# A change to a kernel

A Trainium2 kernel in raw Bass. Each change is traced through the code before it is run; then its result is given, and at the end why.

## The inputs

From the reference program:

~~~python
kernel_name = 'mk_lm_tower_d1_tok_ids768_r4_e2d473'
~~~

The reference program's inputs, by name, type and shape:

~~~text
x: int32 [16, 256]
L0_tok_emb: float32 [8000, 192]
L0_tok_Wq: float32 [192, 768]
L0_tok_bq: float32 [768]
L0_tok_Wk: float32 [192, 768]
L0_tok_bk: float32 [768]
L0_tok_Wv: float32 [192, 768]
L0_tok_bv: float32 [768]
L0_tok_Wo: float32 [768, 192]
L0_tok_bo: float32 [192]
L0_tok_W1: float32 [192, 768]
L0_tok_b1: float32 [768]
L0_tok_W2: float32 [768, 192]
L0_tok_b2: float32 [192]
L0_tok_ln1_w: float32 [256, 192]
L0_tok_ln1_b: float32 [256, 192]
L0_tok_ln2_w: float32 [256, 192]
L0_tok_ln2_b: float32 [256, 192]
L0_attn_Wq: float32 [192, 192]
L0_attn_bq: float32 [192]
L0_attn_Wk: float32 [192, 192]
L0_attn_bk: float32 [192]
L0_attn_Wv: float32 [192, 192]
L0_attn_bv: float32 [192]
L0_attn_Wpk: float32 [192, 192]
L0_attn_bpk: float32 [192]
L0_attn_Wpv: float32 [192, 192]
L0_attn_bpv: float32 [192]
L0_ffn_ln1_g: float32 [192]
L0_ffn_ln1_b: float32 [192]
L0_ffn_qkv_w: float32 [192, 576]
L0_ffn_qkv_b: float32 [576]
L0_ffn_proj_w: float32 [192, 192]
L0_ffn_proj_b: float32 [192]
L0_ffn_ln2_g: float32 [192]
L0_ffn_ln2_b: float32 [192]
L0_ffn_gate_w: float32 [192, 8]
L0_ffn_w1: float32 [8, 192, 768]
L0_ffn_b1: float32 [8, 768]
L0_ffn_w2: float32 [8, 768, 192]
L0_ffn_b2: float32 [8, 192]
~~~

## The kernel

This version passes the check below. Parts that the changes do not touch are left out, as marked.

~~~python
import concourse.bass as bass
from concourse import mybir
from contextlib import ExitStack
P = 128
B, S, D, H = 16, 256, 192, 768
V = 8000
C = 96
CK = (C, C + 1)
NT = S // P
HC = H // P
HEADS, HD = 12, 16
NJ = 3
NE = 8
CHUNK = 32
# ... lines 15 to 28 stand in the diff
            "S0b", "S0a", "m0", "E0b", "E0a", "S1b", "o0", "S1a", "m1", "E1b", "E1a", "S2b", "o1", "S2a", "m2", "E2b", "E2a",
            "o2", "proj", "x2T", "logit", "rank"]
ACT_STEPS = ["yT", "v1", "p1", "y1T", "gelu", "hT", "v2", "pv", "e2", "wT",
             "xT", "v3", "qk1", "P0b", "P0a", "P1b", "P1a", "P2b", "P2a", "x2T"]
POOL_STEPS = ["idx", "r1", "r2", "r3", "r4", "r5", "base"]
DVE_STEPS = ["y", "q1", "max1", "p1T", "rr", "R1", "bs1", "mv1", "sq1", "st1", "nv1", "ve1", "z1", "y1",
             "R2", "bs2", "mv2", "sq2", "st2", "nv2", "ve2", "z2", "y2",
             "bs3", "mv3", "ve3", "h", "ph", "q2", "prod", "sc", "t1", "nm", "mr1", "t2", "mr2", "sel", "w",
             "den", "rden", "real", "u", "hn", "bs4", "mv4", "ve4", "x3", "qk0", "qk2",
# ... lines 38 to 44 stand in the diff
        "proj", "x2", "x2T", "logit", "rank"]
TURNS = (["xT", "y", "qk", "yT", "S0b", "q1", "S0a", "s1", "m0", "E0", "p1T", "S1b", "a1", "o0", "stat1", "S1a", "y1", "y1T",
          "m1", "E1", "f", "S2b", "stat2", "o1", "y2", "h", "S2a", "h_ph", "m2", "E2", "q2", "o2", "s2", "topk1", "proj",
          "topk2", "x2", "w", "x2T", "logit", "sum", "rank", "x3"])
class At:
    def __init__(self, names):
        self.names, self.next = names, {s: 0 for s in SLOTS}
# ... lines 52 to 57 left out
def block_kernel(nc, A, out):
    f32, i32, u32 = mybir.dt.float32, mybir.dt.int32, mybir.dt.uint32
# ... lines 60 to 63 left out
    with ctx:
        def sb(name, shape, dt=f32):
            return ctx.enter_context(nc.sbuf_tensor(name, shape, dt))
        def two(name, shape, dt=f32):
            return [sb(f"{name}_{s}", shape, dt) for s in SLOTS]
        def sem(name):
            return ctx.enter_context(nc.semaphore(name))
        const = sb("const", [P, sum(CONSTS.values())])
        K, at = {}, 0
# ... lines 73 to 75 left out
        ident = K["ident"]
# ... lines 77 to 84 left out
        e_w1, e_w2, e_b1, e_b2 = ([arena[:, e_at[h_][i]:e_at[h_][i + 1]] for h_ in range(2)] for i in range(4))
        bo_row, b2_row = sb("bo_row", [C + 1, D]), sb("b2_row", [C + 1, D])
        a_wq, a_wk, a_wpk = (sb(f"a_{x}", [C, 2, D + 1]) for x in ("wq", "wk", "wpk"))
        m_qk1, m_qk2, m_qpk = (sb(f"m_{x}", [C + 1, 2, D + 1]) for x in ("qk1", "qk2", "qpk"))
        m_vo, m_ff = sb("m_vo", [C + 1, 2, D]), sb("m_ff", [C + 1, 2, D])
        w_v2, w_pv = sb("w_v2", [C + 1, 2, D]), sb("w_pv", [C + 1, 2, D])
        w_qk = sb("w_qk", [C + 1, 2, 2 * NJ * P])
        w_v3 = sb("w_v3", [C + 1, 2, D])
        w_proj = sb("w_proj", [P, NJ, D])
        w_gate = sb("w_gate", [C, 2, NE])
        ln1w, ln1b, ln2w, ln2b = (sb(f"ln{x}", [P, NT * D]) for x in ("1w", "1b", "2w", "2b"))
        affine = sb("affine", [C, 2, 4])
# ... lines 97 to 109 stand in the diff
        keys = [early[s][:, 0:NJ * 4 * S].rearrange("p (j i n) -> p j i n", j=NJ, i=4) for s in SLOTS]
        pP, pT = ([early[s][:, (2 * k) * S:(2 * k + 2) * S].rearrange("p (t n) -> p t n", t=NT) for s in SLOTS] for k in range(2))
        pr, qT = ([early[s][0:C + 1, (2 * k) * S:(2 * k + 2) * S].rearrange("p (c n) -> p c n", c=2) for s in SLOTS]
                  for k in range(2, 4))
        sc, sr = ([early[s][:, 8 * S + k * 3 * P:8 * S + (k + 1) * 3 * P] for s in SLOTS] for k in range(2))
        g_f = [early[s][:, 8 * S + 6 * P:] for s in SLOTS]
        vv, pv = two("vv", [P, NT, D]), two("pv", [P, NT, D])
        queries = two("queries", [P, NJ, S])
        vx = two("vx", [P, NT, HEADS, 32])
        prob = two("prob", [P, NT, 4, S])
        mb = two("mb", [P, NT, P])
        sh = two("sh", [P, S])
        on = two("on", [P, NJ, S])
        sm = two("sm", [P, 96])
        top = two("top", [P, 2 * NT, 8])
        ix = two("ix", [P, NT, 8], u32)
        oh = two("oh", [P, 2, NT, NE])
        rk = two("rk", [P, 2, NT, NE])
        lg = two("lg", [P, NT, NE])
        cnt = two("cnt", [P, NT, NE])
# ... lines 130 to 146 stand in the diff
        consts_loaded = sem("consts_loaded")
        tower_loaded = sem("tower_loaded")
        fold_mm = sem("fold_products_in_psum")
        fold_cp = sem("fold_products_copied")
        pool_preset, dve_preset = sem("pool_preset"), sem("dve_preset")
        pe_done = [sem(f"pe_done_{s}") for s in SLOTS]
        act_done = [sem(f"act_done_{s}") for s in SLOTS]
        dve_done = [sem(f"dve_done_{s}") for s in SLOTS]
        pool_done = [sem(f"pool_done_{s}") for s in SLOTS]
        gathered = [sem(f"gathered_{s}") for s in SLOTS]
# ... lines 157 to 175 stand in the diff
                for par in range(2):
                    e = pair * 2 + par
                    count = eng.value_load(steps_of[0:1, bass.ds(e, 1)], min_val=1, max_val=B * S // STEP)
                    before = eng.value_load(steps_of[0:1, bass.ds(e + NE, 1)], min_val=0, max_val=MAX_STEPS - 1)
                    if first is not None:
                        first(par, e, before)
                    with eng.Fori(0, count) as t:
                        body(par, e, t, before + t)
        def total_steps(eng):
            return (eng.value_load(steps_of[0:1, NE - 1:NE], min_val=1, max_val=B * S // STEP)
                    + eng.value_load(steps_of[0:1, 2 * NE - 1:2 * NE], min_val=0, max_val=MAX_STEPS - 1))
        def staggered(eng, chain, now):
            running_chain, stage = {}, {}
            def half(late, early, n_late, n_early):
                if late is not None:
                    now[late] = n_late
                if early is not None:
                    now[early] = n_early
                    running_chain[early] = chain(early)
                    stage[early] = next(running_chain[early])
                for name in TURNS:
                    s = late if name in LATE else early
                    if s is not None and stage[s] == name:
                        stage[s] = next(running_chain[s], None)
            half(None, 0, None, 0)
            with eng.Fori(0, ROUNDS - 1) as n:
                half(0, 1, n, n)
# ... lines 203 to 208 stand in the diff
        rest = [(w_v2, "w_v2"), (w_pv, "w_pv"), (w_qk, "w_qk"), (w_v3, "w_v3"), (w_proj, "w_proj"), (w_gate, "w_gate"),
                (ln1w, "ln1w"), (ln1b, "ln1b"), (ln2w, "ln2w"), (ln2b, "ln2b"), (affine, "affine")]
        block = ctx.enter_context(nc.Block())
        @block.sync
        def _(sp):
            sp.dma_start(ids[:], A["ids"]).then_inc(consts_loaded, 16)
            sp.dma_start(const[:], A["const"]).then_inc(consts_loaded, 16)
            for dst, name in tower:
                if name in ("bo", "b2"):
                    sp.dma_start(dst[C:C + 1, :], A[name]).then_inc(tower_loaded, 16)
                else:
                    sp.dma_start(dst[:], A[name]).then_inc(tower_loaded, 16)
            for dst, name in rest:
                if name.startswith("w_") and name not in ("w_proj", "w_gate"):
                    sp.dma_start(dst[0:C, 0, :], A[name][0:C, :]).then_inc(loaded, 16)
                    sp.dma_start(dst[:, 1, :], A[name][C:2 * C + 1, :]).then_inc(loaded, 16)
# ... lines 225 to 253 stand in the diff
        def products(lhsT, rhs, n_chunks, width):
            for half in range(2):
                for k in range(n_chunks):
                    last = nc.tensor.matmul(ps[0][0:C + 1, half, 0:width],
# ... lines 258 to 263 left out
        def _(pe):
            pe.wait_ge(tower_loaded, 16 * len(tower))
            for k, (lhsT, rhs, n_chunks, width, _, _) in enumerate(folds):
# ... lines 267 to 269 left out
            pe.wait_ge(fold_cp, len(folds))
            pe.wait_ge(loaded, n_loaded)
            pe.wait_ge(consts_loaded, 32)
# ... lines 273 to 279 stand in the diff
                                                   v[:, t, c * C:(c + 1) * C], ident)
                return last
            def project_T(s, w, act, bank):
# ... lines 283 to 288 left out
            def project(s, w, act, bank, rows=CK, width=D):
# ... lines 290 to 295 left out
            now = {}
            def dve(s, name):
                pe.wait_ge(dve_done[s], dve_at.after(now[s], name))
            def act(s, name):
                pe.wait_ge(act_done[s], act_at.after(now[s], name))
            def chain(s):
# ... lines 302 to 306 left out
                project_T(s, m_qk1, xT, 1).then_inc(pe_done[s], pe_at.step(s, "q1"))
                project(s, m_vo, xT, 2).then_inc(pe_done[s], pe_at.step(s, "v1"))
# ... lines 309 to 338 left out
                project(s, m_ff, xT, 3).then_inc(pe_done[s], pe_at.step(s, "f"))
# ... lines 340 to 354 left out
                project_T(s, m_qk2, xT, 2).then_inc(pe_done[s], pe_at.step(s, "q2"))
                project_T(s, m_qpk, xT, 3).then_inc(pe_done[s], pe_at.step(s, "q3"))
                project(s, w_v2, xT, 0).then_inc(pe_done[s], pe_at.step(s, "v2"))
# ... lines 358 to 382 left out
                last.then_inc(pe_done[s], pe_at.step(s, "sum"))
                yield "xT"
                dve(s, "x3")
                transposes(s, h, 0).then_inc(pe_done[s], pe_at.step(s, "xT"))
                yield "qk"
                act(s, "xT")
                project(s, w_v3, xT, 0).then_inc(pe_done[s], pe_at.step(s, "v3"))
# ... lines 390 to 449 left out
                dve(s, "x2")
                transposes(s, x2, 0).then_inc(pe_done[s], pe_at.step(s, "x2T"))
                yield "logit"
                act(s, "x2T")
                project(s, w_gate, xT, 2, rows=(C, C), width=NE).then_inc(pe_done[s], pe_at.step(s, "logit"))
# ... lines 455 to 457 left out
                nc.tensor.matmul(r[:, 0:NE], K["before"], cnt[s][:, 0, :], start=True, stop=True)
                nc.tensor.matmul(r[:, NE:2 * NE], K["before"], cnt[s][:, 1, :], start=True, stop=False)
                nc.tensor.matmul(r[:, NE:2 * NE], K["ones"], cnt[s][:, 0, :], start=False, stop=True)
                nc.tensor.matmul(r[:, 2 * NE:3 * NE], K["ones"], cnt[s][:, 0, :], start=True, stop=False)
# ... lines 462 to 474 stand in the diff
            def weights(par, e, g):
                pe.wait_ge(e_loaded, e * 64 + 64)
                pe.sem_inc(pe_passed, 1)
            def step(par, e, t, g):
                def up(k):
                    w = e_w1[par][0:C, :].rearrange("p (c n) -> p c n", c=2)
                    for c in range(2):
                        last = nc.tensor.matmul(ps[0][:, k % 4, 0:STEP], w[:, c, k * P:(k + 1) * P], eT[0:C, c, :],
                                                start=(c == 0), stop=(c == 1))
                    last.then_inc(h_psum, 1)
                def down(k):
                    pe.wait_ge(h_ready, g * HC + (k + 1))
                    w = e_w2[par].rearrange("p (c n) -> p c n", c=HC)
                    for t_ in range(NT):
# ... lines 489 to 495 stand in the diff
                    if k == 1:
                        pe.wait_ge(y_ready, g + 1)
                    down(k - 1)
                pe.wait_ge(x_loaded, g * 16 + 32)
                turn()
                down(HC - 1).then_inc(y_psum, 1)
            each_step(pe, step, weights)
        @block.scalar
        def _(act):
            act.wait_ge(loaded, n_loaded)
            now = {}
            def pe(s, name):
                act.wait_ge(pe_done[s], pe_at.after(now[s], name))
            def dve(s, name):
                act.wait_ge(dve_done[s], dve_at.after(now[s], name))
            def copy_T(s, name):
                pe(s, name)
                nc.scalar.copy(xT[s][0:C, :, :], ps[s][0:C, 0, :]).then_inc(act_done[s], act_at.step(s, name))
# ... lines 514 to 519 left out
            def chain(s):
# ... lines 521 to 549 left out
                nc.scalar.activation(small(s, 7), small(s, 5), ACT.Exp, bias=small(s, 1)).then_inc(
# ... lines 551 to 565 left out
                for j in range(NJ):
                    yield f"E{j}"
                    for t in (1, 0):
                        part = f"{j}{'ab'[t]}"
                        pe(s, "E" + part)
                        nc.scalar.activation(prob[s][:, t, :, :].rearrange("p i n -> p (i n)"),
                                             ps[s][:, 2 * t:2 * t + 2, :].rearrange("p i n -> p (i n)"), ACT.Exp,
                                             scale=HD ** -0.5).then_inc(act_done[s], act_at.step(s, "P" + part))
                yield "x2T"
                affine_T(s, "x2T", 2)
            staggered(act, chain, now)
            for s in SLOTS:
                dve(s, "dg")
            nc.scalar.activation(logit_gap[:], logit_gap[:], ACT.Exp).then_inc(gap_exp, 1)
            def weights(par, e, g):
                act.wait_ge(e_loaded, e * 64 + 64)
            def step(par, e, t, g):
                for k in range(HC):
                    act.wait_ge(h_psum, g * HC + (k + 1))
# ... lines 585 to 597 stand in the diff
                    nc.gpsimd.indirect_dma_start(
                        out=emb[s][:, t, :], out_offset=None, in_=A["emb"],
                        in_offset=bass.IndirectOffsetOnAxis(ap=idx[s][:, t:t + 1].bitcast(u32), axis=0)).then_inc(gathered[s], 16)
            def load_expert(e, par):
                for dst, name in ((e_w1[par][0:C, :], "e_w1"), (e_w2[par], "e_w2"), (e_b1[par], "e_b1"), (e_b2[par], "e_b2")):
                    nc.gpsimd.dma_start(dst, A[name][bass.ds(e, 1), :, :].rearrange("e p n -> p (e n)")).then_inc(e_loaded, 16)
            pool.wait_ge(fold_cp, len(folds))
            for s in SLOTS:
                nc.gpsimd.tensor_copy(idx[s][:], ids[:, s * NT:(s + 1) * NT]).then_inc(pool_preset, 1)
# ... lines 607 to 612 stand in the diff
            def rsqrt(s, name, wait, at, width):
                dve(s, wait)
                nc.gpsimd.tensor_tensor(small(s, at + width, width), small(s, at, width), K["power"][:, 0:width],
                                        ALU.pow).then_inc(pool_done[s], pool_at.step(s, name))
            def chain(s):
                yield "y"
                dve(s, "y")
                nc.gpsimd.tensor_copy(idx[s][:], ids[:, bass.ds((now[s] + 1) * (2 * NT) + s * NT, NT)]).then_inc(
                    pool_done[s], pool_at.step(s, "idx"))
                pool.wait_ge(pool_done[s], pool_at.after(now[s], "idx"))
                pool.sem_inc(pool_passed, 1)
# ... lines 624 to 628 left out
                yield "y2"
                rsqrt(s, "r3", "ve3", 20, 2)
                yield "sum"
# ... lines 632 to 634 left out
                nc.gpsimd.tensor_tensor(base[:, bass.ds(now[s] * 2 + s, 1), :].rearrange("p b d -> p (b d)"), hn[s][:], x3[s][:],
                                        ALU.add).then_inc(pool_done[s], pool_at.step(s, "base"))
                yield "rank"
                dve(s, "slot")
                pool.sem_inc(pool_passed, 1)
                for k in range(2):
# ... lines 641 to 682 stand in the diff
                nc.vector.memset(xT[s][C:C + 1, :, :], 1.0)
                nc.vector.memset(phT[s][C:C + 1, :, :], 1.0)
                nc.vector.memset(small(s, 94), 0.0)
            dve.wait_ge(consts_loaded, 32)
            nc.vector.tensor_copy(running[:], K["region"]).then_inc(dve_preset, 1)
            for k, (_, _, _, width, dst, bias) in enumerate(folds):
                dve.wait_ge(fold_mm, k + 1)
                scale = float(D) ** -0.5 if k >= 3 else 1.0
                last = nc.vector.tensor_scalar(dst[:, :, 0:width], ps[0][0:C + 1, 0:2, 0:width], scale, None, ALU.mult)
                last.then_inc(fold_cp, 1)
                if bias is not None:
                    dve.wait_ge(fold_cp, k + 1)
                    nc.vector.tensor_tensor(dst[C:C + 1, 1, :], dst[C:C + 1, 1, :], bias[C:C + 1, :], ALU.add).then_inc(dve_preset, 1)
            dve.wait_ge(dve_preset, 3)
            dve.wait_ge(pool_preset, 1 + len(SLOTS))
            dve.wait_ge(loaded, n_loaded)
            now = {}
            def pe(s, name):
                dve.wait_ge(pe_done[s], pe_at.after(now[s], name))
            def act(s, name):
                dve.wait_ge(act_done[s], act_at.after(now[s], name))
            def pool(s, name):
                dve.wait_ge(pool_done[s], pool_at.after(now[s], name))
            def mark(ins, s, name):
                ins.then_inc(dve_done[s], dve_at.step(s, name))
            def link(ins, s, name):
                mark(ins, s, name)
                dve.wait_ge(dve_done[s], dve_at.after(now[s], name))
            def plain():
                dve.sem_inc(dve_passed, 1)
            def tile(x, s, t):
                return x[s][:, t * D:(t + 1) * D]
# ... lines 715 to 729 left out
            def norm2d_out(s, k, b, dst):
                pool(s, f"r{k}")
                dve.wait_ge(dve_done[s], dve_at.after(now[s], f"z{k}"))
                link(nc.vector.scalar_tensor_tensor(dst[s][:], z[s][:], small(s, 15), b[:], ALU.mult, ALU.add),
                     s, f"y{k}")
            def row_stats(s, k, src):
                for t in range(NT):
                    last = nc.vector.bn_stats(small(s, 32 + 6 * t, 6), tile(src, s, t))
                link(last, s, f"bs{k}")
                plain()
                for t in range(NT):
                    last = nc.vector.bn_aggr(small(s, 16 + 2 * t, 2), small(s, 32 + 6 * t, 6))
                link(last, s, f"mv{k}")
            def variances(s):
# ... lines 744 to 750 stand in the diff
                return (x[s][:, 0:P], x[s][:, P:3 * P])
            def chain(s):
                yield "y"
                dve.wait_ge(gathered[s], (now[s] + 1) * 32)
                mark(nc.vector.tensor_tensor(y[s][:], emb[s][:].rearrange("p t d -> p (t d)"), K["pos"], ALU.add), s, "y")
                yield "q1"
                pe(s, "q1")
                mark(nc.vector.tensor_copy(flat(qT[s]), ps[s][0:C + 1, 1, :]), s, "q1")
                yield "s1"
                pe(s, "s1")
                mark(nc.vector.tensor_reduce(small(s, 0, 2), ps[s][:, 3, :].rearrange("p (t n) -> p t n", t=NT),
# ... lines 762 to 798 left out
                dve.wait_ge(dve_done[s], dve_at.after(now[s], "ph"))
# ... lines 800 to 835 left out
                link(nc.vector.tensor_tensor(small(s, 54, 2), small(s, 54, 2), K["real"], ALU.mult), s, "real")
# ... lines 837 to 860 left out
                def maxima(j, t):
                    part = f"{j}{'ab'[t]}"
# ... lines 863 to 872 left out
                for j in range(NJ):
# ... lines 874 to 883 left out
                    mark(nc.vector.tensor_tensor(q, ps[s][:, 0, 0:S], q, ALU.add), s, f"qm{j}")
# ... lines 885 to 888 left out
                link(nc.vector.tensor_tensor(x3[s][:], ps[s][:, 1, 0:NT * D], x3[s][:], ALU.add), s, "xx")
                row_stats(s, 5, x3)
                mark(nc.vector.tensor_scalar(small(s, 20, 2), variances(s), LN_EPS, None, ALU.add), s, "ve5")
# ... lines 892 to 897 stand in the diff
                plain()
                for t in range(NT):
                    last = nc.vector.max(top[s][:, t, :], lg[s][:, t, :])
                link(last, s, "top")
                plain()
                for t in range(NT):
                    last = nc.vector.max_index(ix[s][:, t, :], top[s][:, t, :], lg[s][:, t, :])
# ... lines 905 to 910 stand in the diff
                link(last, s, "oh")
                mark(nc.vector.tensor_tensor(flat(cnt[s]), flat(oh[s][:, 0, :, :]), flat(oh[s][:, 1, :, :]), ALU.add), s, "cnt")
                mark(nc.vector.tensor_tensor(logit_gap[:, bass.ds(now[s] * 2 + s, 1), :].rearrange("p b t -> p (b t)"), top[s][:, 0:NT, 1], top[s][:, 0:NT, 0], ALU.subtract), s, "dg")
                yield "rank"
                pe(s, "rank")
                link(nc.vector.tensor_tensor(pos_e[s][:], ps[s][:, 3, 0:NT * NE].rearrange("p (t e) -> p t e", t=NT),
                                             running[:].unsqueeze(1).to_broadcast([P, NT, NE]), ALU.add), s, "pos")
                link(nc.vector.tensor_tensor(running[:], ps[s][:, 3, NT * NE:3 * NE], running[:], ALU.add), s, "run")
                link(nc.vector.tensor_tensor(rk[s][:], oh[s][:], pos_e[s][:].unsqueeze(1).to_broadcast([P, 2, NT, NE]),
                                             ALU.mult), s, "pick")
# ... lines 921 to 951 stand in the diff
                last.then_inc(xT_ready, 1)
            def weights(par, e, g):
# ... lines 954 to 1002 stand in the diff
def constants(np):
    p = np.arange(P)[:, None]
    f = np.float32
    c = {"ident": np.eye(P), "ones": np.ones((P, P)), "mean": np.full((P, P), 1.0 / P), "before": p < np.arange(P)[None, :]}
    pos = np.arange(S, dtype=f)[:, None]
    i = np.arange(D, dtype=f)[None, :]
    ang = pos / np.power(f(10000.0), i / f(D))
    enc = np.where(np.arange(D)[None, :] % 2 == 0, np.sin(ang), np.cos(ang)).astype(f)
    c["pos"] = enc.reshape(NT, P, D).transpose(1, 0, 2).reshape(P, NT * D)
    s = np.arange(2 * P)[None, :]
    c["mask"] = np.concatenate([np.where(s[:, :P] < p, 0.0, MASKED), np.where((s >= p) & (s < p + P), 0.0, MASKED)], 1)
    c["seq"] = np.concatenate([s[:, :P] == p - 1, s == p + P - 1], 1)
    ph = np.zeros((P, S))
    for t in range(1, S):
        first = (t - 1) // CHUNK * CHUNK
        own = 0 if t <= P else P
        ph[first - own:t - own, t] = 1.0 / (t - first)
    c["phrase"] = ph
# ... lines 1021 to 1028 stand in the diff
    g = {k: np.ascontiguousarray(v) for k, v in inp.items()}
    f = np.float32
    rows = lambda w, b: np.concatenate([w, b[None, :]], 0)
    hid = lambda w: w.reshape(HC, P, -1).transpose(1, 0, 2)
    a = {"const": constants(np)}
    ids = np.zeros(((B + 2) * NT, P), np.int32)
    ids[:B * NT] = g["x"].reshape(B * NT, P)
# ... lines 1036 to 1038 left out
    a["t_wq"], a["t_wk"], a["t_wv"], a["t_w1"] = (hid(rows(g[t + w], g[t + b]).T) for w, b in
# ... lines 1040 to 1075 left out
~~~

## The check

Each version is built for the chip and then run in the instruction-level simulator with its race detector on. The run must end, and the outputs must be finite and agree with the reference within bounds. A version can fail by a data race, a semaphore race, a deadlock, NaN or inf, wrong values, a read of memory that it has not written, or a refusal by the build. The simulator fills memory that was never written with NaN and refuses most reads of bytes that still belong to an earlier tile.

## Change 1, to the kernel above

~~~diff
--- before.py
+++ after.py
@@ -15,14 +15,17 @@
 SLOTS = (0, 1)
 ROUNDS = B // len(SLOTS)
 STEP = 256
-REG = B * S + STEP
+REG = STEP + B * S
+ROW = D + 2
+RESULTS = 2 * B * S
 MAX_STEPS = 2 * B * S // STEP + NE
+BACK = 4
 MASKED = -1.0e30
 TAKEN = -3.0e38
 TAKEN_BELOW = -1.0e38
 LN_EPS = 1e-5
 CONSTS = {"ident": 128, "ones": 128, "mean": 128, "before": 128, "pos": 384, "mask": 384, "seq": 384,
-          "phrase": 256, "real": 2, "head": 4, "expert": 8, "region": 8, "row": 1, "power": 4}
+          "phrase": 256, "real": 2, "head": 4, "expert": 8, "region": 8, "place": B * NT, "power": 4}
 PE_STEPS = ["yT", "q1", "v1", "s1", "p1T", "a1", "stat1", "y1T", "f", "stat2",
             "hT", "ph", "q2", "q3", "v2", "pv", "phr", "s2", "wT", "sum",
             "xT", "v3", "qk0", "qk1", "qk2",
@@ -38,7 +41,7 @@
              "max0b", "max0a", "qm0", "max1b", "sh0", "rc0", "on0", "max1a", "qm1",
              "max2b", "sh1", "rc1", "on1", "max2a", "qm2", "sh2", "rc2", "on2",
              "xx", "bs5", "mv5", "ve5", "x2", "lg", "top", "ix", "ixf", "oh", "cnt", "dg",
-             "pos", "run", "pick", "slotf", "slot", "slots"]
+             "pos", "run", "pick", "slotf", "slot"]
 EARLY = ["y", "yT", "q1", "s1", "p1T", "a1", "stat1", "y1", "y1T", "f", "stat2", "y2", "h", "h_ph", "q2", "s2",
          "topk1", "topk2", "w", "sum", "x3"]
 LATE = ["xT", "qk", "S0b", "S0a", "m0", "E0", "S1b", "o0", "S1a", "m1", "E1", "S2b", "o1", "S2a", "m2", "E2", "o2",
@@ -97,13 +100,11 @@
         base = sb("base", [P, B, NT * D])
         gates = sb("gates", [P, B, NT, 2])
         logit_gap = sb("logit_gap", [P, B, NT])
-        place = sb("place", [P, B, 2 * NT])
-        place_t, place_s = sb("place_t", [P, B * 2 * NT]), sb("place_s", [P, B * 2 * NT])
-        slot_of = sb("slot_of", [P, B, 2 * NT], u32)
         running = sb("running", [P, NE])
         emb = two("emb", [P, NT, D])
         idx = two("idx", [P, NT], i32)
-        y, z, y2, h, hn, x3, x2 = (two(x, [P, NT * D]) for x in ("y", "z", "y2", "h", "hn", "x3", "x2"))
+        y, z, y2, h, hn, x3 = (two(x, [P, NT * D]) for x in ("y", "z", "y2", "h", "hn", "x3"))
+        x2 = two("x2", [P, NT, ROW])
         xT = two("xT", [C + 1, 2, S])
         phT = two("phT", [C + 1, 2, S])
         early = two("early", [P, 8 * S + 6 * P + NT * D])
@@ -130,17 +131,18 @@
         pos_e = two("pos_e", [P, NT, NE])
         slots = two("slots", [P, 2 * NT], u32)
         ps = [ctx.enter_context(nc.psum_tensor(f"ps{s}", [P, 4, 512], f32)) for s in SLOTS]
-        dram_x = nc.dram_tensor("expert_rows", [NE * REG, D], f32, kind="Internal").ap()
-        dram_y = nc.dram_tensor("expert_results", [MAX_STEPS * STEP, D], f32, kind="Internal").ap()
-        zeros = sb("zeros", [P, D])
-        pad = sb("pad", [P, 2 * NE], u32)
+        dram_x = nc.dram_tensor("expert_rows", [NE * REG, ROW], f32, kind="Internal").ap()
+        dram_y = nc.dram_tensor("expert_results", [RESULTS + 2, D], f32, kind="Internal").ap()
+        idle = sb("idle", [P, ROW])
         table = sb("table", [P, 4 * NE])
-        steps_of = sb("steps_of", [P, 2 * NE], i32)
-        ex, eT, eh, ey = h[0], xT[0], prob[0], y[0]
+        steps_of = sb("steps_of", [P, 3 * NE], i32)
+        ex = early[0][:, 0:NT * ROW].rearrange("p (t w) -> p t w", w=ROW)
+        eT, ey = xT[0], y[0]
         eh = prob[0][:].rearrange("p t i n -> p (t i) n")
-        back = [prob[1][:].rearrange("p t i n -> p (t i n)")[:, s * 4 * D:(s + 1) * 4 * D].rearrange("p (k d) -> p k d", d=D)
-                for s in SLOTS]
-        final = z
+        goes = sb("goes", [P, NT, 2])
+        goes_f, goes_to = sb("goes_f", [P, NT]), sb("goes_to", [P, NT], u32)
+        back = [early[1][:, k * 4 * D:(k + 1) * 4 * D].rearrange("p (t x) -> p t x", t=NT) for k in range(BACK)]
+        final = [x[s] for x in (z, y2) for s in SLOTS]
         def small(s, at, n=1):
             return sm[s][:, at:at + n]
         loaded = sem("weights_loaded")
@@ -157,19 +159,15 @@
         scattered = [sem(f"scattered_{s}") for s in SLOTS]
         stored = sem("stored")
         dve_passed, pool_passed, pe_passed = sem("dve_passed"), sem("pool_passed"), sem("pe_passed")
-        ranked, padded, padded_at = sem("counts_ready"), sem("padding_written"), sem("padding_places_ready")
+        ranked, idle_written = sem("counts_ready"), sem("idle_rows_written")
         e_loaded = sem("expert_weights_loaded")
         x_loaded, x_turned, xT_ready = sem("x_loaded"), sem("x_turned"), sem("xT_ready")
         h_psum, h_ready, y_psum, y_ready = sem("h_psum"), sem("h_ready"), sem("y_psum"), sem("y_ready")
-        y_stored, y_free = sem("y_stored"), sem("y_free")
-        v_chain, y_zeroed, placed = sem("vector_chain"), sem("y_zeroed"), sem("result_places_ready")
-        back_there = [sem(f"back_there_{s}") for s in SLOTS]
-        back_free = [sem(f"back_free_{s}") for s in SLOTS]
-        back_idx = sem("back_idx")
+        y_scattered, y_free, goes_done = sem("y_scattered"), sem("y_free"), sem("goes_done")
+        v_chain = sem("vector_chain")
+        back_there, back_free, summed, final_stored, final_free = (
+            [sem(f"{x}_{k}") for k in range(BACK)] for x in ("back_there", "back_free", "summed", "final_stored", "final_free"))
         gap_exp = sem("gap_exp")
-        summed = [sem(f"summed_{s}") for s in SLOTS]
-        final_stored = [sem(f"final_stored_{s}") for s in SLOTS]
-        final_free = [sem(f"final_free_{s}") for s in SLOTS]
         def each_step(eng, body, first=None):
             eng.wait_ge(ranked, 1)
             with eng.Fori(0, NE // 2) as pair:
@@ -203,6 +201,8 @@
                 half(1, 0, n, n + 1)
             half(0, 1, ROUNDS - 1, ROUNDS - 1)
             half(1, None, ROUNDS - 1, None)
+        def by_tile(x, s):
+            return x2[s][:, :, 0:D] if x is x2 else x[s][:].rearrange("p (t d) -> p t d", d=D)
         pe_at, act_at, dve_at, pool_at = At(PE_STEPS), At(ACT_STEPS), At(DVE_STEPS), At(POOL_STEPS)
         tower = [(t_wq, "t_wq"), (t_wk, "t_wk"), (t_wv, "t_wv"), (t_wo, "t_wo"), (t_w1, "t_w1"), (t_w2, "t_w2"),
                  (bo_row, "bo"), (b2_row, "b2"), (a_wq, "a_wq"), (a_wk, "a_wk"), (a_wpk, "a_wpk")]
@@ -225,29 +225,33 @@
                 else:
                     sp.dma_start(dst[:], A[name]).then_inc(loaded, 16)
             sp.wait_ge(pool_preset, 1)
-            sp.dma_start(dram_y.rearrange("(p r) d -> p r d", p=P),
-                         zeros[:].unsqueeze(1).to_broadcast([P, MAX_STEPS * STEP // P, D])).then_inc(y_zeroed, 16)
+            for e in range(NE):
+                sp.dma_start(dram_x[e * REG:e * REG + STEP, :].rearrange("(t p) w -> p t w", p=P),
+                             idle[:].unsqueeze(1).to_broadcast([P, STEP // P, ROW])).then_inc(idle_written, 16)
             for s in SLOTS:
                 sp.wait_ge(scattered[s], 64 * ROUNDS)
-            sp.wait_ge(padded, 16 * 2 * NE)
+            first_row = {}
+            def find_rows(par, e, g):
+                first_row[par] = sp.value_load(steps_of[0:1, bass.ds(e + 2 * NE, 1)], min_val=0, max_val=NE * REG - STEP)
             def load_rows(par, e, t, g):
-                sp.wait_ge(x_turned, g + 1)
-                sp.dma_start(ex[:].rearrange("p (t d) -> p t d", d=D),
-                             dram_x[bass.ds(e * REG + t * STEP, STEP), :].rearrange("(t p) d -> p t d", p=P)).then_inc(x_loaded, 16)
-            each_step(sp, load_rows)
-            sp.wait_ge(x_turned, total_steps(sp) + 1)
-            sp.dma_start(ex[:].rearrange("p (t d) -> p t d", d=D),
-                         dram_x[0:STEP, :].rearrange("(t p) d -> p t d", p=P)).then_inc(x_loaded, 16)
-            with sp.Fori(0, ROUNDS) as n:
-                for s in SLOTS:
-                    sp.wait_ge(summed[s], n + 1)
-                    sp.dma_start(out[bass.ds(n * 2 + s, 1), :, :].rearrange("b (t p) d -> p (b t) d", p=P),
-                                 final[s][:].rearrange("p (t d) -> p t d", d=D)).then_inc(final_stored[s], 16)
-                for s in SLOTS:
-                    sp.wait_ge(final_stored[s], (n + 1) * 16)
-                    sp.sem_inc(final_free[s], 1)
+                sp.wait_ge(xT_ready, g + 1)
+                row = nc.s_assert_within(first_row[par] + t * STEP, 0, NE * REG - STEP, skip_runtime_bounds_check_because=(
+                    "an expert's steps end at the last row of its region and begin at the idle rows at the earliest"))
+                sp.dma_start(ex, dram_x[bass.ds(row, STEP), :].rearrange("(t p) w -> p t w", p=P)).then_inc(x_loaded, 16)
+            each_step(sp, load_rows, find_rows)
+            sp.wait_ge(xT_ready, total_steps(sp) + 1)
+            sp.dma_start(ex, dram_x[0:STEP, :].rearrange("(t p) w -> p t w", p=P)).then_inc(x_loaded, 16)
+            with sp.Fori(0, B // BACK) as n:
+                for k in range(BACK):
+                    sp.wait_ge(summed[k], n + 1)
+                    sp.dma_start(out[bass.ds(n * BACK + k, 1), :, :].rearrange("b (t p) d -> p (b t) d", p=P),
+                                 final[k][:].rearrange("p (t d) -> p t d", d=D)).then_inc(final_stored[k], 16)
+                for k in range(BACK):
+                    sp.wait_ge(final_stored[k], (n + 1) * 16)
+                    sp.sem_inc(final_free[k], 1)
+            for k in range(BACK):
+                sp.wait_ge(final_stored[k], B // BACK * 16)
             for s in SLOTS:
-                sp.wait_ge(final_stored[s], ROUNDS * 16)
                 sp.wait_ge(gathered[s], 32 * (ROUNDS + 1))
             sp.wait_ge(e_loaded, 64 * (NE + 1))
         n_loaded = 16 * (len(rest) + 4)
@@ -273,7 +277,7 @@
             pe.wait_ge(pool_preset, 1 + len(SLOTS))
             pe.wait_ge(dve_preset, 3)
             def transposes(s, src, bank):
-                v = src[s][:].rearrange("p (t d) -> p t d", d=D)
+                v = by_tile(src, s)
                 for c in range(2):
                     for t in range(NT):
                         last = nc.tensor.transpose(ps[s][0:C, bank, c * S + t * P:c * S + (t + 1) * P],
@@ -462,13 +466,11 @@
                 nc.tensor.matmul(r[:, 2 * NE:3 * NE], K["ones"], cnt[s][:, 1, :], start=False,
                                  stop=True).then_inc(pe_done[s], pe_at.step(s, "rank"))
             staggered(pe, chain, now)
-            pe.sem_inc(x_turned, 1)
-            rows = ex[:].rearrange("p (t d) -> p t d", d=D)
             def turn():
                 for c in range(2):
                     for t in range(NT):
                         last = nc.tensor.transpose(ps[1][0:C, 2, c * S + t * P:c * S + (t + 1) * P],
-                                                   rows[:, t, c * C:(c + 1) * C], ident)
+                                                   ex[:, t, c * C:(c + 1) * C], ident)
                 last.then_inc(x_turned, 1)
             pe.wait_ge(x_loaded, 16)
             turn()
@@ -489,7 +491,7 @@
                         last = nc.tensor.matmul(ps[1][:, t_, 0:D], eh[:, k, t_ * P:(t_ + 1) * P], w[:, k, :],
                                                 start=(k == 0), stop=(k == HC - 1))
                     return last
-                pe.wait_ge(xT_ready, g + 1)
+                pe.wait_ge(xT_ready, g + 2)
                 up(0)
                 for k in range(1, HC):
                     up(k)
@@ -585,13 +587,20 @@
                     nc.scalar.activation(eh[:, k, :], ps[0][:, k % 4, 0:STEP], ACT.Gelu,
                                          bias=e_b1[par][:, k:k + 1]).then_inc(h_ready, 1)
             each_step(act, step, weights)
+            act.wait_ge(y_scattered, total_steps(act) * 32)
+            with act.Fori(0, B // BACK) as n:
+                for k in range(BACK):
+                    act.wait_ge(back_free[k], n + 1)
+                    act.dma_start(back[k], dram_y[bass.ds((n * BACK + k) * (2 * S), 2 * S), :].rearrange(
+                        "(t p x) d -> p t (x d)", t=NT, p=P)).then_inc(back_there[k], 16)
         @block.gpsimd
         def _(pool):
             for s in SLOTS:
                 nc.gpsimd.memset(vx[s][:], 1.0)
                 last = nc.gpsimd.memset(mb[s][:], 0.0)
-            last = nc.gpsimd.memset(zeros[:], 0.0)
-            last.then_inc(pool_preset, 1)
+            nc.gpsimd.memset(idle[:], 0.0).then_inc(pool_passed, 1)
+            pool.wait_ge(pool_passed, 1)
+            nc.gpsimd.memset(idle[:, D:D + 1], float(RESULTS)).then_inc(pool_preset, 1)
             pool.wait_ge(consts_loaded, 32)
             def gather(s):
                 for t in range(NT):
@@ -607,6 +616,7 @@
                 pool.wait_ge(pool_preset, 2 + s)
                 gather(s)
             load_expert(0, 0)
+            pool.wait_ge(idle_written, 16 * NE)
             now = {}
             def dve(s, name):
                 pool.wait_ge(dve_done[s], dve_at.after(now[s], name))
@@ -641,42 +651,25 @@
                     for t in range(NT):
                         nc.gpsimd.indirect_dma_start(
                             out=dram_x, out_offset=bass.IndirectOffsetOnAxis(ap=slots[s][:, k * NT + t:k * NT + t + 1], axis=0),
-                            in_=x2[s][:, t * D:(t + 1) * D], in_offset=None).then_inc(scattered[s], 16)
+                            in_=x2[s][:, t, :], in_offset=None).then_inc(scattered[s], 16)
                 pool.wait_ge(scattered[s], (now[s] + 1) * 64)
                 pool.sem_inc(pool_passed, 1)
             staggered(pool, chain, now)
-            pool.wait_ge(y_zeroed, 16)
-            pool.wait_ge(padded_at, 1)
-            for k in range(2 * NE):
-                nc.gpsimd.indirect_dma_start(out=dram_x, out_offset=bass.IndirectOffsetOnAxis(ap=pad[:, k:k + 1], axis=0),
-                                             in_=zeros[:], in_offset=None).then_inc(padded, 16)
             pool.sem_inc(y_free, 1)
             def next_weights(par, e, g):
                 pool.wait_ge(y_psum, g + 1)
                 pool.sem_inc(pool_passed, 1)
                 load_expert((e + 1) % NE, 1 - par)
-            def store(par, e, t, g):
+            def scatter(par, e, t, g):
                 pool.wait_ge(y_ready, g + 2)
                 pool.sem_inc(pool_passed, 1)
-                row = nc.s_assert_within(g, 0, MAX_STEPS - 1, skip_runtime_bounds_check_because=(
-                    "the experts' steps sum to MAX_STEPS at most: two rows for each token and a part of a step for each expert"))
-                nc.gpsimd.dma_start(dram_y[bass.ds(row * STEP, STEP), :].rearrange("(t p) d -> p t d", p=P),
-                                    ey[:].rearrange("p (t d) -> p t d", d=D)).then_inc(y_stored, 16)
-                pool.wait_ge(y_stored, g * 16 + 16)
+                for t_ in range(NT):
+                    nc.gpsimd.indirect_dma_start(
+                        out=dram_y, out_offset=bass.IndirectOffsetOnAxis(ap=goes_to[:, t_:t_ + 1], axis=0),
+                        in_=ey[:, t_ * D:(t_ + 1) * D], in_offset=None).then_inc(y_scattered, 16)
+                pool.wait_ge(y_scattered, g * 32 + 32)
                 pool.sem_inc(y_free, 1)
-            each_step(pool, store, next_weights)
-            pool.wait_ge(placed, 1)
-            with pool.Fori(0, ROUNDS) as n:
-                for s in SLOTS:
-                    pool.wait_ge(back_free[s], n + 1)
-                    nc.gpsimd.tensor_copy(slots[s][:], slot_of[:, bass.ds(n * 2 + s, 1), :].rearrange("p b k -> p (b k)")).then_inc(
-                        back_idx, 1)
-                    pool.wait_ge(back_idx, n * 2 + s + 1)
-                    pool.sem_inc(pool_passed, 1)
-                    for k in range(2 * NT):
-                        nc.gpsimd.indirect_dma_start(out=back[s][:, k, :], out_offset=None, in_=dram_y,
-                                                     in_offset=bass.IndirectOffsetOnAxis(ap=slots[s][:, k:k + 1], axis=0)).then_inc(
-                            back_there[s], 16)
+            each_step(pool, scatter, next_weights)
         @block.vector
         def _(dve):
             for s in SLOTS:
@@ -744,7 +737,7 @@
                 return sm[s][:, 16:20].rearrange("p (t x) -> p t x", x=2)[:, :, 1]
             def standardise(dst, src, s, r):
                 for t in range(NT):
-                    last = nc.vector.tensor_scalar(tile(dst, s, t), tile(src, s, t), small(s, 16 + 2 * t), small(s, r + t),
+                    last = nc.vector.tensor_scalar(by_tile(dst, s)[:, t, :], tile(src, s, t), small(s, 16 + 2 * t), small(s, r + t),
                                                    ALU.subtract, ALU.mult)
                 return last
             def bands(x, s):
@@ -892,6 +885,7 @@
                 yield "x2"
                 pool(s, "r5")
                 mark(standardise(x2, x3, s, 22), s, "x2")
+                nc.vector.tensor_copy(x2[s][:, :, D], K["place"][:, bass.ds((now[s] * 2 + s) * NT, NT)])
                 yield "logit"
                 pe(s, "logit")
                 link(nc.vector.tensor_copy(flat(lg[s]), ps[s][:, 2, 0:NT * NE]), s, "lg")
@@ -905,6 +899,7 @@
                 link(last, s, "ix")
                 chosen = small(s, 56, 4).rearrange("p (k t) -> p k t", k=2)
                 link(nc.vector.tensor_copy(chosen, ix[s][:, :, 0:2].rearrange("p t k -> p k t")), s, "ixf")
+                nc.vector.tensor_copy(x2[s][:, :, D + 1], chosen[:, 0, :])
                 for k in range(2):
                     last = nc.vector.tensor_tensor(oh[s][:, k, :, :], K["expert"].unsqueeze(1).to_broadcast([P, NT, NE]),
                                                    chosen[:, k, :].unsqueeze(2).to_broadcast([P, NT, NE]), ALU.is_equal)
@@ -921,31 +916,29 @@
                 link(nc.vector.tensor_reduce(small(s, 60, 4), rk[s][:].rearrange("p k t e -> p (k t) e"), AX.X, ALU.add),
                      s, "slotf")
                 mark(nc.vector.tensor_copy(slots[s][:], small(s, 60, 4)), s, "slot")
-                mark(nc.vector.tensor_copy(place[:, bass.ds(now[s] * 2 + s, 1), :].rearrange("p b k -> p (b k)"), small(s, 60, 4)),
-                     s, "slots")
             staggered(dve, chain, now)
             v_links = [0]
             def link_v(ins):
                 v_links[0] += 1
                 ins.then_inc(v_chain, 1)
                 dve.wait_ge(v_chain, v_links[0])
-            for k in range(2):
-                last = nc.vector.tensor_scalar(table[:, k * NE:(k + 1) * NE], running[:], K["row"], float(k * P), ALU.add, ALU.add)
-            link_v(last)
-            nc.vector.tensor_copy(pad[:], table[:, 0:2 * NE]).then_inc(padded_at, 1)
-            link_v(nc.vector.tensor_tensor(table[:, 2 * NE:3 * NE], running[:], K["region"], ALU.subtract))
-            link_v(nc.vector.tensor_scalar(table[:, 3 * NE:4 * NE], table[:, 2 * NE:3 * NE], 1.0, float(STEP - 1), ALU.max,
-                                           ALU.add))
-            link_v(nc.vector.tensor_copy(steps_of[:, NE:2 * NE], table[:, 3 * NE:4 * NE]))
+            filled, steps_f, upto = (table[:, k * NE:(k + 1) * NE] for k in range(3))
+            link_v(nc.vector.tensor_tensor(filled, running[:], K["region"], ALU.subtract))
+            link_v(nc.vector.tensor_scalar(filled, filled, 1.0, float(STEP - 1), ALU.max, ALU.add))
+            link_v(nc.vector.tensor_copy(steps_of[:, NE:2 * NE], filled))
             link_v(nc.vector.tensor_scalar(steps_of[:, 0:NE], steps_of[:, NE:2 * NE], STEP.bit_length() - 1, None,
                                            ALU.logical_shift_right))
-            link_v(nc.vector.tensor_copy(table[:, 0:NE], steps_of[:, 0:NE]))
-            link_v(nc.vector.tensor_tensor_scan(table[:, NE:2 * NE], K["ones"][:, 0:NE], table[:, 0:NE], 0.0, ALU.mult, ALU.add))
-            link_v(nc.vector.tensor_tensor(table[:, 2 * NE:3 * NE], table[:, NE:2 * NE], table[:, 0:NE], ALU.subtract))
-            nc.vector.tensor_copy(steps_of[:, NE:2 * NE], table[:, 2 * NE:3 * NE]).then_inc(ranked, 1)
+            link_v(nc.vector.tensor_copy(steps_f, steps_of[:, 0:NE]))
+            link_v(nc.vector.tensor_tensor_scan(upto, K["ones"][:, 0:NE], steps_f, 0.0, ALU.mult, ALU.add))
+            link_v(nc.vector.tensor_tensor(upto, upto, steps_f, ALU.subtract))
+            link_v(nc.vector.scalar_tensor_tensor(filled, steps_f, float(-STEP), running[:], ALU.mult, ALU.add))
+            nc.vector.tensor_copy(steps_of[:, 2 * NE:3 * NE], filled)
+            nc.vector.tensor_copy(steps_of[:, NE:2 * NE], upto).then_inc(ranked, 1)
+            dve.sem_inc(xT_ready, 1)
             dve.sem_inc(y_ready, 1)
             def spread(g):
-                dve.wait_ge(x_turned, g + 2)
+                dve.wait_ge(x_turned, g + 1)
+                nc.vector.tensor_copy(goes[:], ex[:, :, D:ROW])
                 for c in range(2):
                     last = nc.vector.tensor_scalar(eT[0:C, c, :], ps[1][0:C, 2, c * S:(c + 1) * S], affine[:, c, 2:3],
                                                    affine[:, c, 3:4], ALU.mult, ALU.add)
@@ -954,49 +947,45 @@
                 dve.wait_ge(e_loaded, e * 64 + 64)
                 dve.sem_inc(dve_passed, 1)
             def step(par, e, t, g):
+                dve.wait_ge(xT_ready, g + 2)
+                dve.wait_ge(y_ready, g + 1)
+                dve.sem_inc(dve_passed, 1)
+                nc.vector.scalar_tensor_tensor(goes_f[:], goes[:, :, 1], K["expert"][:, bass.ds(e, 1)], goes[:, :, 0],
+                                               ALU.not_equal, ALU.add).then_inc(goes_done, 1)
+                dve.wait_ge(goes_done, g + 1)
                 spread(g + 1)
                 dve.wait_ge(y_psum, g + 1)
                 dve.wait_ge(y_free, g + 1)
                 nc.vector.tensor_tensor(ey[:].rearrange("p (t d) -> p t d", d=D), ps[1][:, 0:2, 0:D],
-                                        e_b2[par].unsqueeze(1).to_broadcast([P, NT, D]), ALU.add).then_inc(y_ready, 1)
+                                        e_b2[par].unsqueeze(1).to_broadcast([P, NT, D]), ALU.add)
+                nc.vector.tensor_copy(goes_to[:], goes_f[:]).then_inc(y_ready, 1)
             spread(0)
-            shift, jump = table[:, 3 * NE:4 * NE], table[:, 0:NE]
-            link_v(nc.vector.scalar_tensor_tensor(shift, table[:, 2 * NE:3 * NE], float(STEP), K["region"], ALU.mult,
-                                                  ALU.subtract))
-            link_v(nc.vector.tensor_tensor(jump[:, 1:NE], shift[:, 1:NE], shift[:, 0:NE - 1], ALU.subtract))
-            flat_place = place[:].rearrange("p b k -> p (b k)")
-            link_v(nc.vector.tensor_copy(place_s[:], flat_place))
-            for e in range(1, NE):
-                link_v(nc.vector.tensor_scalar(place_t[:], flat_place, float(e * REG), jump[:, e:e + 1], ALU.is_ge, ALU.mult))
-                link_v(nc.vector.tensor_tensor(place_s[:], place_s[:], place_t[:], ALU.add))
-            nc.vector.tensor_copy(slot_of[:].rearrange("p b k -> p (b k)"), place_s[:]).then_inc(placed, 1)
             dve.wait_ge(gap_exp, 1)
             link_v(nc.vector.tensor_scalar(gates[:, :, :, 1], logit_gap[:], 1.0, None, ALU.add))
             link_v(nc.vector.reciprocal(gates[:, :, :, 0], gates[:, :, :, 1]))
             link_v(nc.vector.tensor_tensor(gates[:, :, :, 1], logit_gap[:], gates[:, :, :, 0], ALU.mult))
             each_step(dve, step, weights)
-            for s in SLOTS:
-                dve.sem_inc(back_free[s], 1)
-                dve.sem_inc(final_free[s], 1)
-            with dve.Fori(0, ROUNDS) as n:
-                for s in SLOTS:
-                    b_ = n * 2 + s
-                    dve.wait_ge(back_there[s], (n + 1) * (16 * 2 * NT))
-                    for t in range(NT):
-                        acc = base[:, bass.ds(b_, 1), t * D:(t + 1) * D].rearrange("p b d -> p (b d)")
-                        g_ = gates[:, bass.ds(b_, 1), t, :].rearrange("p b k -> p (b k)")
-                        last = nc.vector.scalar_tensor_tensor(acc, back[s][:, t, :], g_[:, 0:1], acc, ALU.mult, ALU.add)
-                    last.then_inc(v_chain, 1)
-                    dve.wait_ge(v_chain, n * 2 + (v_links[0] + 1 + s))
-                    dve.wait_ge(final_free[s], n + 1)
-                    for t in range(NT):
-                        acc = base[:, bass.ds(b_, 1), t * D:(t + 1) * D].rearrange("p b d -> p (b d)")
-                        g_ = gates[:, bass.ds(b_, 1), t, :].rearrange("p b k -> p (b k)")
-                        last = nc.vector.scalar_tensor_tensor(final[s][:, t * D:(t + 1) * D], back[s][:, NT + t, :], g_[:, 1:2],
-                                                              acc, ALU.mult, ALU.add)
-                    last.then_inc(summed[s], 1)
-                    dve.wait_ge(summed[s], n + 1)
-                    dve.sem_inc(back_free[s], 1)
+            for k in range(BACK):
+                dve.sem_inc(back_free[k], 1)
+                dve.sem_inc(final_free[k], 1)
+            with dve.Fori(0, B // BACK) as n:
+                for k in range(BACK):
+                    b_ = n * BACK + k
+                    dve.wait_ge(back_there[k], (n + 1) * 16)
+                    dve.wait_ge(final_free[k], n + 1)
+                    for choice in range(2):
+                        for t in range(NT):
+                            g_ = gates[:, bass.ds(b_, 1), t, choice:choice + 1].rearrange("p b k -> p (b k)")
+                            acc = final[k][:, t * D:(t + 1) * D]
+                            old = base[:, bass.ds(b_, 1), t * D:(t + 1) * D].rearrange("p b d -> p (b d)") if choice == 0 else acc
+                            last = nc.vector.scalar_tensor_tensor(acc, back[k][:, t, choice * D:(choice + 1) * D], g_, old,
+                                                                  ALU.mult, ALU.add)
+                        if choice == 0:
+                            last.then_inc(v_chain, 1)
+                            dve.wait_ge(v_chain, n * BACK + (v_links[0] + 1 + k))
+                    last.then_inc(summed[k], 1)
+                    dve.wait_ge(summed[k], n + 1)
+                    dve.sem_inc(back_free[k], 1)
 def flat(x):
     x = x[:] if not isinstance(x, bass.AP) else x
     return x.rearrange("p a b -> p (a b)")
@@ -1021,8 +1010,8 @@
     c["real"] = np.stack([np.arange(P) > 0, np.ones(P)], 1)
     c["head"] = np.arange(P)[:, None] // 32 == np.arange(4)[None, :]
     c["expert"] = np.tile(np.arange(NE), (P, 1))
-    c["region"] = np.tile(np.arange(NE) * REG, (P, 1))
-    c["row"] = p
+    c["region"] = np.tile(np.arange(NE) * REG + STEP, (P, 1))
+    c["place"] = 2 * (np.arange(B * NT)[None, :] * P + p)
     c["power"] = np.full((P, 4), -0.5)
     return np.concatenate([c[name].astype(f) for name in CONSTS], 1)
 def layouts(np, inp):
~~~

### Trace

**1. The diff in order.**
- Constants: region e becomes 256 idle rows and then up to 4096 token rows (`REG` = 4352). `ROW` = 194, `RESULTS` = 8192, `BACK` = 4. Const "row" is replaced by "place" (32 columns). DVE step "slots" goes.
- Buffers: `place*`, `slot_of`, `zeros` and `pad` go. `x2` becomes [P, 2, 194]. New are `idle`, `goes`, `goes_f`, `goes_to`. `ex` lies in `early[0]`, `back` in `early[1]`, `final` in z and y2. `dram_y` has 8194 rows.
- Semaphores: `idle_written`, `y_scattered`, `goes_done`, and four each of the return-path ones.
- SP: writes idle rows, loads from `first_row`, paces on `xT_ready`, stores with four buffers.
- PE: the initial `x_turned` increment goes; the `xT_ready` target becomes g + 2.
- ACT: loads `back`. Pool: scatters results, no padding or gathers.
- DVE: writes two columns of `x2`, a new step table, `goes`, and a new final sum.

**2. Space and shapes.** `ex` uses 2·194 = 388 of the 8·256 + 6·128 + 384 = 3200 floats of `early[0]`. `back` uses 4·768 = 3072 of `early[1]`. Each view is [P, 2, 384], and "(t p x) d -> p t (x d)" with 512 rows gives x = 2, hence [P, 2, 384]. The buffers removed outweigh `idle` (776 B), 124 B of const and the small tiles, so no sum is needed. `by_tile` gives [P, 2, 192] for either layout.

**3. Idle rows.** Pool clears `idle`, waits `pool_passed` 1, writes 8192.0 in column 192 and increments `pool_preset`. Could another increment satisfy that wait first? The printed sequencer increments of `pool_passed` come later on Pool itself, so none can. SP waits `pool_preset` 1 and sends eight DMAs; `pool.wait_ge(idle_written, 16 * NE)` awaits 128 before any token scatter. SP's later read of idle rows is ordered through that wait and `scattered`. No cycle: SP issues every earlier load before waiting on Pool.

**4. The two extra columns of x2.** Column 192 is copied after `mark(..., "x2")`, with no increment of its own. PE may transpose at that moment, but only columns 0:D. Do the scatters see both columns? They wait for dve "slot", which comes later on VectorE; that queue is strict FIFO by the Trainium skill, and linked instructions with waits lie in between. `chosen` is linked before column 193 reads it. Next round's writes follow `pool(s, "r5")`, and Pool reaches r5 only after `scattered` (now + 1)·64. Both directions are ordered.

**5. Region arithmetic.** `running` starts at e·4352 + 256. For count 0: max(0,1) + 255 = 256, one step, first row e·4352, all idle. For count 300: 555 >> 8 = 2 steps, first row base + 256 + 300 − 512 = base + 44, so 212 idle rows lead. For count 4096: 16 steps, first row base + 256, ending exactly at the region's end. SP's limits hold. `upto` becomes the exclusive prefix, with links between dependent instructions. The copy to columns 16:24 of `steps_of` precedes, on the same FIFO queue, the copy that raises `ranked`. Total steps are at most 40, as before.

**6. Pipeline counts.** DVE raises `xT_ready` to 1; SP load 0 waits 1, giving `x_loaded` 16. PE's `turn()` makes `x_turned` 1. `spread(0)` waits 1 (g + 1), copies `goes`, writes `eT`, and makes `xT_ready` 2. SP load 1 waits 2, so `ex` is overwritten only after the transposes and the copy. PE step 0 waits 2, runs `up`, then waits `x_loaded` 32 and turns. At g = 5, SP's load of step 6 waits 7, supplied by `spread(5)`; PE waits 7 and `x_loaded` 112; `spread(6)` waits `x_turned` 7. At the end SP waits total + 1 and loads the extra rows, and PE's last wait total·16 + 16 is met. No deadlock appears.

**7. early[0] taken over.** Could tower work still use it? SP first waits all 64·8 of both `scattered`. Those follow "slot", which follows the late chain's products, exponentials and row sums. The removed PE increment leaves no dangling target.

**8. goes.** DVE waits `xT_ready` g + 2 for the copy and `y_ready` g + 1 for the previous reader of `goes_f`. (first choice ≠ e) + place gives place for the first choice and place + 1 for the second. `goes_done` then protects `goes` from the next `spread`. The scalar is fp32 [P, 1] at a register offset, a form the earlier `gates` operand already had. `ey` and `goes_to` are both written after `y_free` g + 1; `y_ready` is on the second, behind the PSUM-reading add in the FIFO queue. Pool waits g + 2 and PE g + 1.

**9. Scatter targets.** Place is 2((2b + t)128 + p) = 512b + 256t + 2p, exactly the layout ACT reads. Rows 0..8191 are each written once by the token choices, so nothing unwritten is read. Idle rows give 8192 for expert 0 and 8193 for the others, inside 8194.

Question: with 212 idle rows, both DMAs of a step write row 8193, and one DMA names it repeatedly; is that a race? The Trainium skill warns that scatter indices should be unique, since only one writer of a repeated row lands. These rows are never read and every idle row's result is equally disposable, so values are safe. The two DMAs share Pool's queue, which does not order their writes. No line separates them, so a detector resolving indirect rows could object; the printed code does not show that it does. Steps are separated by `y_scattered` g·32 + 32.

**10. Return path.** ACT waits total·32, which covers every scatter, then `back_free` 1. DVE gives that after all steps, so `early[1]` is idle. Trip 0, k = 0: 16 arrives, choice 0 sums into `final`, one `v_chain` increment reaches links + 1, choice 1 adds in place, `summed` is 1. Trip 3, k = 3: target links + 12 + 4, matching 16 increments. `final_free` is first raised by DVE, then by SP after `final_stored`. z and y2 are finished by then, and `ey` is y[0], separate. Choice 0 uses gate 0 and the first half of `back`.

**11. Weighing.** Counts, bounds and index arithmetic all close. The riskiest access is the repeated spare row in step 9; it harms no value, since ACT reads only rows 0..8191, but its unordered writes remain the chief way to fail, as a data race. The riskiest reuse, `ex` over `early[0]`, is closed by `sp.wait_ge(xT_ready, g + 1)` after the `scattered` waits. The forecast is a pass, with that reservation.

Verdict before the run: it passes the check (chance of passing: 72 in 100).

### Result

The version failed with a data race.

~~~text
RaceCondition: Single-core race (core 0)
WRITE(expert_results) without proper synchronization with prior op WRITE(expert_results) that updates y_scattered to 144, but this WRITE only waited on y_scattered >= 128. Both are SDMA packets (numbered per (queue, engine) ring, over the whole run, in the order their producers registered them): prior is packets on SWDGE queue 0 (qPoolDynamic) engines 0,1,2,3,4,5,6,7,8,9,10,11,12,13,14,15 (#124 on engine 0); current is packets on SWDGE queue 0 (qPoolDynamic) engines 0,1,2,3,4,5,6,7 (#125 on engine 0): the two DMAs spray these bytes over their engines differently (or the simulator does not know [cut]
Prior Instruction I-2395 :  PL DMACopy out=[dt.float32@expert_results_set:[[192, 8194], [1, 192]]] in=[dt.float32@y_0_set:[[384, 128], [1, 192]], dt.uint32@goes_to_set:[[2, 128], [1, 1]], R[Pool_last_index_2393]] queue=qPoolDynamic mode=Copy oob_is_err=True cce_op=AluOpType.bypass single_packet=False ant_dge_precooked=False  update:S[y_scattered]+=16
Current Instruction I-2398 :  PL DMACopy out=[dt.float32@expert_results_set:[[192, 8194], [1, 192]]] in=[dt.float32@y_0_set+192:[[384, 128], [1, 192]], dt.uint32@goes_to_set+1:[[2, 128], [1, 1]], R[Pool_last_index_2396]] queue=qPoolDynamic mode=Copy oob_is_err=True cce_op=AluOpType.bypass single_packet=False ant_dge_precooked=False  update:S[y_scattered]+=16
~~~

## Trying a fix

Step 9 found it: at g = 4 the first `goes_to` scatter raises `y_scattered` to 144, while the second waited only for 128. Both write `expert_results`, likely spare row 8193. The message is cut after the engine spray. A wait between them orders the step's writes.

~~~diff
--- before.py
+++ after.py
@@ -668,5 +668,6 @@
                         out=dram_y, out_offset=bass.IndirectOffsetOnAxis(ap=goes_to[:, t_:t_ + 1], axis=0),
                         in_=ey[:, t_ * D:(t_ + 1) * D], in_offset=None).then_inc(y_scattered, 16)
-                pool.wait_ge(y_scattered, g * 32 + 32)
+                    pool.wait_ge(y_scattered, g * 32 + (t_ + 1) * 16)
+                    pool.sem_inc(pool_passed, 1)
                 pool.sem_inc(y_free, 1)
             each_step(pool, scatter, next_weights)
~~~

At g = 4 Pool now waits for 144 before the second scatter and for 160 before `y_free`, so every pair of scatters is ordered; ACT's total·32 is unchanged. The extra `pool_passed` increments come after its only printed wait. No space is added. Repeated rows inside one DMA remain, but the message names two DMAs and those rows are never read. The return path has not yet run, so a hidden fault there is the main risk. Chance of passing: 85 in 100.

The patched version failed with a data race.

~~~text
RaceCondition: Single-core race (core 0)
READ(base) without proper synchronization with prior op WRITE(base) which is Pool instruction #225, but this READ is only synchronized with Pool instructions through #224.
Prior Instruction I-2306 :  PL TensorTensor out=[dt.float32@base_set+5760:[[6144, 128], [1, 384]]] in=[dt.float32@hn_1_set:[[384, 128], [1, 384]], dt.float32@x3_1_set:[[384, 128], [1, 384]]] op=AluOpType.add  update:S[pool_done_1]++1
[cut]
~~~

### A second try, on top of the first

The run shows the first fault gone; another that it hid now shows. The final sum on VectorE reads `base`, but its waits reach Pool only through #224; #225, the slot 1 add into column 5760 (sequence 15), raises only `pool_done_1`. Formerly Pool's later `tensor_copy` into `slots`, awaited through `back_idx`, preceded the gathers behind `back_there`, so #225 was ordered too. The change moved the loads to ACT and removed that copy. The new path runs through `y_scattered`, DMA completions on Pool's queue, and `y_free`, raised by `sem_inc`; neither reports the add's completion. VectorE needs the last "base" count of both slots before the sum. One place in front of the loop serves, since Pool writes `base` only in the tower. The message is cut after the prior instruction.

~~~diff
--- before.py
+++ after.py
@@ -967,4 +967,6 @@
             link_v(nc.vector.tensor_tensor(gates[:, :, :, 1], logit_gap[:], gates[:, :, :, 0], ALU.mult))
             each_step(dve, step, weights)
+            for s in SLOTS:
+                pool(s, "base")
             for k in range(BACK):
                 dve.sem_inc(back_free[k], 1)
~~~

After `staggered`, `now` is ROUNDS − 1 for both slots, so the helper waits on `pool_done` for the last "base", which covers #225 and every Pool add before it. Pool made those increments before its expert steps, so no cycle arises, and no space is used. ACT's wait for "dg" after its own `staggered` has the same form. The reused z, y2 and `early[1]` could still hide an ordering fault, but their traced users have finished. Chance of passing: 86 in 100.

The patched version passed the check.

The last run passes with both waits. The run before it had the first wait alone, and the first message was gone; the patched version was not run on a chip. The first wait orders writes on whose outcome no output depends, so there it serves the check; the second orders an add whose result the final sum reads. It gives up the overlap of a step's two scatters, also in steps whose scatters share no row. A single scatter can still name 8192 or 8193 many times; a row of its own for each idle row of a step would remove the repeats. That needs different places for the two halves of a step, which the broadcast of one `idle` tile does not give.

## Why change 1 failed

The rule for the scatters stands in the Trainium skill: a common queue does not order two DMAs' writes. Before the change, each step stored its rows with one DMA into rows of its own, so no two stores met.

This pair would not change a value on a chip: ACT reads rows 0 to 8191 only, so whichever spare write lands is discarded.

The second fault has another rule, also in the Trainium skill: a sequencer's increment waits only until earlier engine instructions are dispatched, not until they complete. `pool.sem_inc(y_free, 1)` therefore says nothing of the completion of an add into `base`. The increment attached to that add does, and so did the one attached to Pool's later `tensor_copy` before the change.

The trace in hindsight. Step 9 met the first cause, "both DMAs of a step write row 8193" and "No line separates them", then let the verdict rest on the row never being read. The check fails on an unordered pair of writes by two DMAs to one row, whatever their use. It left open whether the detector resolves the rows of an indirect write, and step 11 then forecast a pass without any ground for thinking that it does not.

The printed code sufficed. In step 5's own case, 212 idle rows put 128 in the first half and 84 in the second, so both scatters hold the spare row.

Step 10 passed over `base`, and the second run reported it. The change removed `pool.wait_ge(back_idx, n * 2 + s + 1)`, which stood behind Pool's "base" writes and ahead of the gathers on which VectorE waited. The step followed the new counts but never asked what ordered the reads of `base` afterwards.

To carry over. When a change sends unused rows to a shared dummy target through several scatters with one wait at the end, count whether two of them can hold that target at once. Such writes fail a race check even when nothing reads the row, so give each row its own place or wait between the scatters. When a change removes a wait, list every buffer that it ordered, and find what orders each one afterwards.
